# A change to a kernel

A Trainium2 kernel in Tile for eight cores. Each change is traced through the code before it is run; then its result is given, and at the end why.

## The inputs

From the reference program:

~~~python
kernel_name = 'mk_sandwich_d2_jaxref_r8_42716a'
~~~

The reference program's inputs, by name, type and shape, before any split over the cores:

~~~text
L0_attn_x: bfloat16 [1, 1024, 256]
L0_attn_Wq: bfloat16 [16, 256, 16]
L0_attn_bq: bfloat16 [16, 16]
L0_attn_Wk: bfloat16 [16, 256, 16]
L0_attn_bk: bfloat16 [16, 16]
L0_attn_Wv: bfloat16 [16, 256, 16]
L0_attn_bv: bfloat16 [16, 16]
L0_attn_Wo: bfloat16 [256, 256]
L0_attn_bo: bfloat16 [256]
L0_ffn_router_w: bfloat16 [32, 256]
L0_ffn_router_b: bfloat16 [32]
L0_ffn_gate_w: bfloat16 [32, 192, 256]
L0_ffn_up_w: bfloat16 [32, 192, 256]
L0_ffn_down_w: bfloat16 [32, 256, 192]
L0_ffn_shared_gate_w: bfloat16 [192, 256]
L0_ffn_shared_up_w: bfloat16 [192, 256]
L0_ffn_shared_down_w: bfloat16 [256, 192]
L1_attn_wq: bfloat16 [256, 256]
L1_attn_wk: bfloat16 [256, 256]
L1_attn_wv: bfloat16 [256, 256]
L1_attn_wo: bfloat16 [256, 256]
L1_ffn_w_norm: bfloat16 [256]
L1_ffn_w_router: bfloat16 [256, 32]
L1_ffn_w_gate: bfloat16 [32, 256, 176]
L1_ffn_w_up: bfloat16 [32, 256, 176]
L1_ffn_w_down: bfloat16 [32, 176, 256]
L1_ffn_sw_gate: bfloat16 [256, 704]
L1_ffn_sw_up: bfloat16 [256, 704]
L1_ffn_sw_down: bfloat16 [704, 256]
L1_ffn_w_shared_gate: bfloat16 [256, 1]
~~~

## The kernel

This version passes the check below.

~~~python
import numpy as np
import ml_dtypes
import concourse.tile as tile
from concourse import bass, mybir
F32 = mybir.dt.float32
BF = mybir.dt.bfloat16
HF = mybir.dt.float16
I32 = mybir.dt.int32
ALU = mybir.AluOpType
ACTF = mybir.ActivationFunctionType
AX = mybir.AxisListType
G8 = [list(range(8))]
ALLC = ("core_a", "core_b", "hbm")
def input_shard_spec():
    return {
        "L0_ffn_gate_w": (ALLC, None, None),
        "L0_ffn_up_w": (ALLC, None, None),
        "L0_ffn_down_w": (ALLC, None, None),
    }
def _tables():
    p = np.arange(128)
    per = np.zeros((8, 128, 272), np.float32)
    lt = np.zeros((8, 128, 8, 128), np.float32)
    inv = 10000.0 ** (-(np.arange(0, 16, 2, dtype=np.float32) / 16.0))
    strict = (p[:, None] < p[None, :]).astype(np.float32)
    eye = np.eye(128, dtype=np.float32)
    for r in range(8):
        ang = (8 * p + r).astype(np.float32)[None, :] * inv[(p % 16) // 2].astype(np.float32)[:, None]
        per[r, :, 16:144] = np.cos(ang)
        per[r, :, 144:272] = np.sin(ang) * np.where(p % 2 == 0, -1.0, 1.0)[:, None]
        rk, ik = p // 16, p % 16
        iq = np.arange(16)
        per[r, :, 0:16] = (ik[:, None] < iq[None, :]) | ((ik[:, None] == iq[None, :]) & (rk[:, None] <= r))
        for q in range(8):
            lt[r, :, q, :] = strict + (eye if q < r else 0.0)
    hm = (p[:, None] // 16 == np.arange(8)[None, :]).astype(np.float32)
    k = np.arange(1024)
    kt = 8 * (16 * (k // 128) + k % 16) + (k // 16) % 8
    qt = 8 * p[None, :] + np.arange(8)[:, None]
    neg = np.where(kt[None, None, :] <= qt[:, :, None], 0.0, -3e38).astype(ml_dtypes.bfloat16)
    return per, lt.reshape(8, 128, 1024).astype(ml_dtypes.bfloat16), eye, hm, neg
def kernel(tc: tile.TileContext, ins: dict, outs: list) -> None:
    nc = tc.nc
    V, S, P, T = nc.vector, nc.scalar, nc.gpsimd, nc.tensor
    per_np, lt_np, eye_np, hm_np, neg_np = _tables()
    neg_d = nc.inline_tensor(neg_np, name="t_neg")
    per_d = nc.inline_tensor(per_np, name="t_per")
    lt_d = nc.inline_tensor(lt_np, name="t_lt")
    eyeb_d = nc.inline_tensor(eye_np.astype(ml_dtypes.bfloat16), name="t_eyeb")
    eyef_d = nc.inline_tensor(eye_np, name="t_eyef")
    hm_d = nc.inline_tensor(hm_np.astype(ml_dtypes.bfloat16), name="t_hm")
    from contextlib import ExitStack
    with ExitStack() as es:
        cst = es.enter_context(tc.sbuf_pool(name="cst", bufs=1))
        wk = es.enter_context(tc.sbuf_pool(name="wk", bufs=1))
        drp = es.enter_context(tc.tile_pool(name="drp", bufs=1, space=bass.MemoryType.DRAM))
        psc = es.enter_context(tc.psum_pool(name="psc", bufs=2))
        psy = es.enter_context(tc.psum_pool(name="psy", bufs=1))
        psg = es.enter_context(tc.psum_pool(name="psg", bufs=3))
        XD = HF
        def ct(shape, dt, name, tag=None):
            return cst.tile(shape, dt, name=name, tag=tag or name)
        def after(later, earlier):
            tc.add_manual_dep(later.ins, earlier.ins.name, mybir.DependencyInfo(mybir.DependencyClass.NoSync, mybir.DependencyReason.DATA), reason="order")
            return later
        pid = nc.sync.partition_id()
        ld = nc.sync.dma_start
        lda = nc.scalar.dma_start
        x0 = ct([128, 256], BF, "x0")
        xsrc = ins["L0_attn_x"][0].rearrange("(i r) d -> i r d", r=8)
        ld(out=x0[:], in_=xsrc[:, bass.ds(pid, 1), :])
        eyeb = ct([128, 128], BF, "eyeb")
        lda(out=eyeb[:], in_=eyeb_d[:, :])
        wqkv0 = ct([128, 3, 16, 32], BF, "wqkv0")
        for k, nm, eng in ((1, "k", lda), (2, "v", ld), (0, "q", ld)):
            eng(out=wqkv0[:, k], in_=ins["L0_attn_W" + nm].rearrange("h (p c) d -> p h (c d)", p=128))
        bqk = ct([128, 2, 2], BF, "bqk")
        for k, nm in enumerate(("q", "k")):
            ld(out=bqk[:, k], in_=ins["L0_attn_b" + nm].rearrange("h d -> (h d)").rearrange("(c p) -> p c", p=128))
        bv = ct([128, 256], BF, "bv")
        ld(out=bv[:], in_=ins["L0_attn_bv"].rearrange("h d -> (h d)").partition_broadcast(128))
        hm = ct([128, 8], BF, "hm")
        ld(out=hm[:], in_=hm_d[:, :])
        per = ct([128, 272], F32, "per")
        ld(out=per[:], in_=per_d.rearrange("r p f -> p r f")[:, bass.ds(pid, 1), :])
        nat = ct([128, 6656], BF, "nat", tag="big")
        g_nat = nat[:, 0:1536].rearrange("p (q h) -> p q h", q=6)
        ld(out=g_nat, in_=ins["L0_ffn_gate_w"].rearrange("e i h -> (e i) h").rearrange("(q p) h -> p q h", p=128))
        u_nat = nat[:, 1536:3072].rearrange("p (q h) -> p q h", q=6)
        d_nat = nat[:, 3072:4608].rearrange("p (a e i) -> p a e i", a=2, e=4)
        wo0 = ct([128, 2, 256], BF, "wo0")
        bo0 = ct([1, 256], BF, "bo0")
        rw_nat = ct([32, 256], BF, "rw_nat")
        rb = ct([128, 32], BF, "rb")
        s_nat = ct([96, 2, 2, 256], BF, "s_nat")
        sd_nat = ct([128, 2, 192], BF, "sd_nat")
        a1_nat = nat[:, 4608:6656].rearrange("p (k a n) -> p k a n", k=4, a=2)
        def loads_l0b(dep):
            for el in (u_nat[0:1, 0, 0:1], d_nat[0:1, 0, 0, 0:1], d_nat[0:1, 1, 0, 0:1], wo0[0:1, 0, 0:1], rw_nat[0:1, 0:1], s_nat[0:1, 0, 0, 0:1], s_nat[0:1, 1, 0, 0:1], sd_nat[0:1, 0, 0:1], a1_nat[0:1, 0, 0, 0:1], a1_nat[0:1, 1, 0, 0:1]):
                P.tensor_copy(el, dep)
            ld(out=u_nat, in_=ins["L0_ffn_up_w"].rearrange("e i h -> (e i) h").rearrange("(q p) h -> p q h", p=128))
            for hc in range(2):
                ld(out=d_nat[:, hc], in_=ins["L0_ffn_down_w"][:, 128 * hc:128 * hc + 128, :].rearrange("e p i -> p e i"))
            ld(out=wo0[:], in_=ins["L0_attn_Wo"].rearrange("(c p) n -> p c n", p=128))
            ld(out=bo0[:], in_=ins["L0_attn_bo"].rearrange("(o n) -> o n", o=1))
            ld(out=rw_nat[:], in_=ins["L0_ffn_router_w"][:, :])
            ld(out=rb[:], in_=ins["L0_ffn_router_b"][:].partition_broadcast(128))
            ld(out=s_nat[:, 0], in_=ins["L0_ffn_shared_gate_w"].rearrange("(c p) h -> p c h", p=96))
            ld(out=s_nat[:, 1], in_=ins["L0_ffn_shared_up_w"].rearrange("(c p) h -> p c h", p=96))
            ld(out=sd_nat[:], in_=ins["L0_ffn_shared_down_w"].rearrange("(c p) i -> p c i", p=128))
            for k, nm in enumerate(("wq", "wk", "wv", "wo")):
                ld(out=a1_nat[:, k], in_=ins["L1_attn_" + nm].rearrange("(c p) n -> p c n", p=128))
        wg1 = ct([128, 32, 2, 176], BF, "wg1")
        wu1 = ct([128, 32, 2, 176], BF, "wu1")
        sg1 = ct([128, 2, 704], BF, "sg1")
        su1 = ct([128, 2, 704], BF, "su1")
        wd1 = ct([128, 50, 256], BF, "wd1")
        ltm = ct([128, 8, 128], BF, "ltm")
        wnb = ct([128, 256], BF, "wnb")
        wrb = ct([128, 2, 33], BF, "wrb")
        def gate_load(tile_elem, dep):
            P.tensor_copy(tile_elem, dep)
        def bulk_a(dep):
            gate_load(ltm[0:1, 0, 0:1], dep)
            gate_load(sg1[0:1, 0, 0:1], dep)
            gate_load(su1[0:1, 0, 0:1], dep)
            ld(out=ltm[:].rearrange("p a b -> p (a b)"), in_=lt_d.rearrange("r p f -> p r f")[:, bass.ds(pid, 1), :])
            ld(out=wnb[:], in_=ins["L1_ffn_w_norm"][:].partition_broadcast(128))
            ld(out=wrb[:, :, 0:32], in_=ins["L1_ffn_w_router"].rearrange("(p c) e -> p c e", p=128))
            ld(out=wrb[:, :, 32:33], in_=ins["L1_ffn_w_shared_gate"].rearrange("(p c) e -> p c e", p=128))
            ld(out=sg1[:], in_=ins["L1_ffn_sw_gate"].rearrange("(p c) f -> p c f", p=128))
            ld(out=su1[:], in_=ins["L1_ffn_sw_up"].rearrange("(p c) f -> p c f", p=128))
            bulk_q(wg1, "gate", 0, dep)
            bulk_q(wu1, "up", 0, dep)
            bulk_q(wg1, "gate", 1, dep)
            bulk_q(wu1, "up", 1, dep)
        def bulk_q(t, nm, q, dep):
            sl = slice(8 * q, 8 * q + 8)
            gate_load(t[0:1, 8 * q, 0, 0:1], dep)
            ld(out=t[:, sl].rearrange("p e c f -> p e (c f)"), in_=ins["L1_ffn_w_" + nm][sl].rearrange("e (p c) f -> p e (c f)", p=128))
        def bulk_b(dep):
            for q in (2, 3):
                bulk_q(wg1, "gate", q, dep)
                bulk_q(wu1, "up", q, dep)
        def bulk_c(dep):
            gate_load(wd1[0:1, 0, 0:1], dep)
            gate_load(wd1[0:1, 44, 0:1], dep)
            ld(out=wd1[:, 44:49], in_=ins["L1_ffn_sw_down"][0:640, :].rearrange("(q p) h -> p q h", p=128))
            ld(out=wd1[0:64, 49], in_=ins["L1_ffn_sw_down"][640:704, :])
            wd_flat = ins["L1_ffn_w_down"].rearrange("e f h -> (e f) h").rearrange("(q p) h -> p q h", p=128)
            for q in range(2):
                gate_load(wd1[0:1, 22 * q, 0:1], dep)
                ld(out=wd1[:, 22 * q:22 * q + 22], in_=wd_flat[:, 22 * q:22 * q + 22])
        mhalf = ct([128, 1], F32, "mhalf")
        P.memset(mhalf[:], -0.5)
        econ = ct([128, 33], F32, "econ")
        wqkr = ct([128, 2, 2, 16, 16], BF, "wqkr")
        Pt = [ct([128, 2, 8, 128], BF, f"Pt{j}") for j in range(8)]
        vaug = ct([128, 8, 16, 17], XD, "vaug")
        ones_row = ct([1, 128], BF, "ones_row")
        maskb = ct([128, 16], BF, "maskb")
        ones_col = ct([128, 1], BF, "ones_col")
        c31 = ct([128, 1], F32, "c31")
        okt = ct([128, 2], F32, "okt")
        mk = ct([128, 34], BF, "mk")
        mall = ct([128, 8, 34], BF, "mall")
        def reorder_w():
            S.copy(wqkr[:, 1], wqkv0[:, 1].rearrange("p h (c d) -> p c h d", c=2))
            S.copy(wqkr[:, 0], wqkv0[:, 0].rearrange("p h (c d) -> p c h d", c=2))
        def consts():
            P.memset(ones_row[:], 1.0)
            P.memset(ones_col[:], 1.0)
            P.memset(c31[:], 31.5)
            P.memset(mk[:, 32:34], 0.0)
            P.memset(econ[:], float(np.e))
            for j in range(1, 8):
                for c in range(2):
                    V.memset(Pt[j][:, c, :, 0:16 * j], 0.0)
            P.memset(vaug[:, :, :, 16:17], 1.0)
        def ln_stats(src, out=None):
            st = wk.tile([128, 6], F32, name="st")
            V.bn_stats(out=st[:], in_=src)
            mv = wk.tile([128, 2], F32, name="mv") if out is None else out
            V.bn_aggr(out=mv[:], in_=st[:])
            return mv
        def rsqrt(var, a, b, name):
            ve = wk.tile([128, 1], F32, name="ve")
            V.tensor_scalar(out=ve[:], in0=var, scalar1=a, scalar2=b, op0=ALU.mult, op1=ALU.add)
            r = wk.tile([128, 1], F32, name=name)
            P.tensor_tensor(out=r[:], in0=ve[:], in1=mhalf[:], op=ALU.pow)
            return r
        def res_ln(src, X, v, eps, name, A=None):
            ve = ct([128, 1], F32, "vE" + name)
            if A is None:
                V.tensor_scalar(out=ve[:], in0=v[:], scalar1=eps, scalar2=None, op0=ALU.add)
            mv = ln_stats(src)
            r = rsqrt(mv[:, 1:2], 1.0, 1e-5, "rstd")
            t = wk.tile([128, 256], F32, name="tc")
            V.tensor_scalar(out=t[:], in0=src, scalar1=mv[:, 0:1], scalar2=None, op0=ALU.subtract)
            scr = wk.tile([128, 256], F32, name="scr", tag="fb")
            sc_ = wk.tile([128, 1], F32, name="cov")
            V.scalar_tensor_tensor(out=scr[:], in0=t[:], scalar=1.0 / 128.0, in1=X[:], op0=ALU.mult, op1=ALU.mult, accum_out=sc_[:])
            a = wk.tile([128, 1], F32, name="va")
            V.scalar_tensor_tensor(out=a[:], in0=mv[:, 1:2], scalar=r[:, 0:1], in1=sc_[:], op0=ALU.mult, op1=ALU.add)
            v2 = ct([128, 1], F32, "v" + name)
            b = wk.tile([128, 1], F32, name="vb")
            if A is None:
                bi = V.scalar_tensor_tensor(out=b[:], in0=a[:], scalar=r[:, 0:1], in1=ve[:], op0=ALU.mult, op1=ALU.add)
            else:
                V.scalar_tensor_tensor(out=v2[:], in0=a[:], scalar=r[:, 0:1], in1=v[:], op0=ALU.mult, op1=ALU.add)
                bi = V.tensor_scalar(out=b[:], in0=v2[:], scalar1=A, scalar2=eps, op0=ALU.mult, op1=ALU.add)
            R = wk.tile([128, 1], F32, name="rstd2")
            P.tensor_tensor(out=R[:], in0=b[:], in1=mhalf[:], op=ALU.pow)
            X2 = ct([128, 256], F32, "X" + name)
            after(V.scalar_tensor_tensor(out=X2[:], in0=t[:], scalar=r[:, 0:1], in1=X[:], op0=ALU.mult, op1=ALU.add), bi)
            if A is None:
                V.scalar_tensor_tensor(out=v2[:], in0=a[:], scalar=r[:, 0:1], in1=v[:], op0=ALU.mult, op1=ALU.add)
            return X2, v2, R
        def pst(dt=F32, n=512):
            return psg.tile([128, n], dt, name="ps", tag="ps")
        wgT = ct([128, 2, 768], BF, "wgT")
        wuT = ct([128, 2, 768], BF, "wuT")
        dT = ct([128, 6, 256], BF, "dT")
        rwT = ct([128, 2, 32], BF, "rwT")
        sT = ct([128, 2, 384], BF, "sT")
        sdT = ct([96, 2, 256], BF, "sdT")
        a1T = ct([128, 4, 2, 256], BF, "a1T")
        a1S = ct([128, 2, 2, 256], BF, "a1S")
        cpy = [lambda o, i: V.tensor_copy(o, i), lambda o, i: S.copy(o, i)]
        ncp = [0]
        def evac(o, i):
            cpy[ncp[0] % 2](o, i)
            ncp[0] += 1
        def prep_gu(src, dst, ev):
            for cc in range(2):
                for q0 in (0, 3):
                    t = pst(BF, 1024)
                    for k in range(3):
                        T.transpose(t[:, 128 * k:128 * k + 128], src[:, q0 + k, 128 * cc:128 * cc + 128], eyeb[:])
                    ev(dst[:, cc, 128 * q0:128 * q0 + 384], t[:, 0:384])
        def prep_l0b():
            ev = evac = lambda o, i: V.tensor_copy(o, i)
            prep_gu(u_nat, wuT, ev)
            dn = d_nat.rearrange("p a e i -> p a (e i)")
            for q0 in (0, 3):
                t = pst(BF, 1024)
                for k in range(3):
                    for hc in range(2):
                        T.transpose(t[:, 256 * k + 128 * hc:256 * k + 128 * hc + 128], dn[:, hc, 128 * (q0 + k):128 * (q0 + k) + 128], eyeb[:])
                ev(dT[:, q0:q0 + 3].rearrange("p a b -> p (a b)"), t[:, 0:768])
            t = pst(BF, 1024)
            for cc in range(2):
                T.transpose(t[:, 32 * cc:32 * cc + 32], rw_nat[:, 128 * cc:128 * cc + 128], eyeb[0:32, 0:32])
            evac(rwT[:].rearrange("p a b -> p (a b)"), t[:, 0:64])
            t = pst(BF, 1024)
            for cc in range(2):
                for gu in range(2):
                    for ic in range(2):
                        o = cc * 384 + gu * 192 + ic * 96
                        T.transpose(t[:, o:o + 96], s_nat[:, gu, ic, 128 * cc:128 * cc + 128], eyeb[0:96, 0:96])
            evac(sT[:].rearrange("p a b -> p (a b)"), t[:, 0:768])
            t = pst(BF, 1024)
            for ic in range(2):
                for hc in range(2):
                    T.transpose(t[0:96, 256 * ic + 128 * hc:256 * ic + 128 * hc + 128], sd_nat[:, hc, 96 * ic:96 * ic + 96], eyeb[:])
            evac(sdT[:].rearrange("p a b -> p (a b)"), t[0:96, 0:512])
        def prep_l1():
            evac = lambda o, i: V.tensor_copy(o, i)
            for k in range(4):
                t = pst(BF, 1024)
                for ic in range(2):
                    for oc in range(2):
                        T.transpose(t[:, 256 * ic + 128 * oc:256 * ic + 128 * oc + 128], a1_nat[:, k, oc, 128 * ic:128 * ic + 128], eyeb[:])
                evac(a1T[:, k].rearrange("p a b -> p (a b)"), t[:, 0:512])
                if k < 2:
                    tv = t[:, 0:512].rearrange("p (m b) -> p m b", b=2)
                    sv = a1S[:, k].rearrange("p a b -> p (a b)").rearrange("p (m b) -> p m b", b=2)
                    for b in range(2):
                        evac(sv[:, :, b], tv[:, :, 1 - b])
        kT_own = [ct([128, 2, 128], BF, f"kTo{l}") for l in range(2)]
        v_own = [ct([128, 256], XD, f"vo{l}") for l in range(2)]
        kv = ct([128, 4096], BF, "kv")
        kT_all = [kv[:, 0:2048].rearrange("p (r c i) -> p r c i", r=8, c=2)] * 2
        v_all = [kv[:, 2048:4096].bitcast(XD).rearrange("p (j f) -> p j f", j=8)] * 2
        bqk32 = ct([128, 2, 2], F32, "bqk32")
        Qm = [ct([128, 8, 128], BF, f"Qm{c}") for c in range(2)]
        kTbf = ct([128, 2048], BF, "kTbf")
        kTb = [kTbf[:, 1024 * c:1024 * c + 1024].rearrange("p (j r a) -> p j r a", j=8, r=8) for c in range(2)]
        eyeh = ct([128, 128], XD, "eyeh")
        def transpose_x(xb, stride2):
            t = pst(XD, 1024)
            for cc in range(2):
                src = xb[:, cc::2] if stride2 else xb[:, 128 * cc:128 * cc + 128]
                T.transpose(t[:, 128 * cc:128 * cc + 128], src, eyeh[:])
            xT = wk.tile([128, 2, 128], XD, name="xT")
            V.tensor_copy(xT[:].rearrange("p a b -> p (a b)"), t[:, 0:256])
            return xT
        def fill(n, eye, rhs, t=None, behind=None):
            t = pst() if t is None else t
            for _ in range(n):
                mm = T.matmul(t[:, 0:256], lhsT=eye[:], rhs=rhs, start=True, stop=True)
                if behind is not None:
                    after(mm, behind)
        def proj(w, xT, kp):
            for c in range(2):
                for cc in range(2):
                    T.matmul(kp[:, 128 * c:128 * c + 128], lhsT=w[cc][:, 128 * c:128 * c + 128], rhs=xT[:, cc], start=cc == 0, stop=cc == 1)
            return kp[:, 0:256].rearrange("p (c t) -> p c t", c=2)
        def rope(out, kp, ks):
            t1 = wk.tile([128, 2, 128], F32, name="rt1", tag="fa")
            t2 = wk.tile([128, 2, 128], F32, name="rt2", tag="fb")
            V.tensor_tensor(out=t1[:], in0=kp, in1=per[:, 16:144].unsqueeze(1).to_broadcast([128, 2, 128]), op=ALU.mult)
            V.tensor_tensor(out=t2[:], in0=ks, in1=per[:, 144:272].unsqueeze(1).to_broadcast([128, 2, 128]), op=ALU.mult)
            V.tensor_tensor(out=out, in0=t1[:], in1=t2[:], op=ALU.add)
        mv0 = ct([128, 2], F32, "mv0")
        X0 = ct([128, 256], F32, "X0")
        v0 = ct([128, 1], F32, "v0")
        def exact_heads(l, yv):
            msk = kv[:, 0:1024]
            pb = kv[:, 1024:2048]
            pT = kv[:, 2048:3072].rearrange("p (j q) -> p j q", j=8)
            sm = Pt[0][:].rearrange("p c h q -> p (c h q)").bitcast(F32)
            ld(out=msk, in_=neg_d.rearrange("r p f -> p r f")[:, bass.ds(pid, 1), :])
            for h in range(16):
                c = h // 8
                sc = psc.tile([128, 2, 512], F32, name="sc")
                for g in range(2):
                    T.matmul(sc[:, g], lhsT=Qm[c][:, h % 8, :], rhs=kTb[c][:, 4 * g:4 * g + 4].rearrange("p j r a -> p (j r a)"), start=True, stop=True)
                V.scalar_tensor_tensor(out=sm, in0=sc[:].rearrange("p g k -> p (g k)"), scalar=0.25, in1=msk, op0=ALU.mult, op1=ALU.add)
                mx = wk.tile([128, 1], F32, name="mx")
                V.tensor_reduce(out=mx[:], in_=sm, axis=AX.X, op=ALU.max)
                V.tensor_scalar(out=mx[:], in0=mx[:], scalar1=-1.0, scalar2=None, op0=ALU.mult)
                S.activation(pb, sm, ACTF.Exp, bias=mx[:, 0:1], scale=1.0)
                t = pst(BF, 1024)
                for j in range(8):
                    T.transpose(t[:, 128 * j:128 * j + 128], pb[:, 128 * j:128 * j + 128], eyeb[:])
                V.tensor_copy(pT.rearrange("p j q -> p (j q)"), t[:])
                for j in range(8):
                    T.matmul(yv[:, h, :], lhsT=pT[:, j], rhs=vaug[:, j, h, :], start=j == 0, stop=j == 7, skip_group_check=True)
        def attention(l, X, v, R, exact):
            xb = wk.tile([128, 256], XD, name="xb")
            if l == 0:
                ln_stats(x0[:], mv0)
                R = rsqrt(mv0[:, 1:2], 1.0, 1e-5, "rstd")
                V.tensor_scalar(out=xb[:], in0=x0[:], scalar1=mv0[:, 0:1], scalar2=R[:, 0:1], op0=ALU.subtract, op1=ALU.mult)
            else:
                V.tensor_scalar(out=xb[:], in0=X[:], scalar1=R[:, 0:1], scalar2=None, op0=ALU.mult)
            if l == 0 and not exact:
                reorder_w()
            xT = transpose_x(xb, l == 0)
            def bank():
                return psc.tile([128, 2, 512], F32, name="sc")[:, 0]
            w0 = [[wqkr[:, k, cc].rearrange("p h d -> p (h d)") for cc in range(2)] for k in range(2)]
            w1 = [[a1T[:, k, cc] for cc in range(2)] for k in range(2)]
            ws = [[a1S[:, k, cc] for cc in range(2)] for k in range(2)]
            kp = proj((w0, w1)[l][1], xT, bank())
            ks = proj(ws[1], xT, bank()) if l == 1 else None
            vp = pst()
            for cc in range(2):
                T.matmul(vp[:, 0:256], lhsT=xT[:, cc], rhs=wqkv0[:, 2, :, 16 * cc:16 * cc + 16] if l == 0 else a1T[:, 2, cc, :], start=cc == 0, stop=cc == 1)
            qp = proj((w0, w1)[l][0], xT, pst())
            qs = proj(ws[0], xT, pst()) if l == 1 else None
            if l == 0:
                V.tensor_tensor(out=kT_own[l][:], in0=kp, in1=bqk[:, 1].unsqueeze(2).to_broadcast([128, 2, 128]), op=ALU.add)
                V.tensor_tensor(out=v_own[l][:], in0=vp[:, 0:256], in1=bv[:], op=ALU.add)
            else:
                rope(kT_own[l][:], kp, ks)
                S.copy(v_own[l][:], vp[:, 0:256])
            with tc.collective(replica_groups=G8, shared_outs=[kT_all[l], v_all[l]], sems=2) as cc_:
                s0, s1 = cc_.sems
                i0 = cc_.remote_dma_broadcast_einops(kT_all[l].rearrange("p r c i -> p r (c i)"), kT_own[l][:].rearrange("p c i -> p (c i)"), remote_sem=s0, repeat="R p f -> S p R f")
                i1 = cc_.remote_dma_broadcast_einops(v_all[l], v_own[l][:], remote_sem=s1, repeat="R (j a) f -> S (R a) j f", sizes={"a": 16})
                cc_.wait_inc(s0, i0, acquire=[kT_all[l]])
                cc_.wait_inc(s1, i1, acquire=[v_all[l]])
            if l == 1:
                fill(0 if exact else 12, eyeh, xT[:].rearrange("p a b -> p (a b)"))
            qr = wk.tile([128, 2, 128], BF, name="qr")
            if l == 0:
                S.copy(bqk32[:], bqk[:])
                for c in range(2):
                    S.activation(qr[:, c], qp[:, c], ACTF.Identity, bias=bqk32[:, 0, c:c + 1], scale=1.0)
                if not exact:
                    prep_gu(g_nat, wgT, S.copy)
            else:
                rope(qr[:], qp, qs)
            for c in range(2):
                (V, P)[c].tensor_tensor(out=Qm[c][:], in0=qr[:, c].unsqueeze(1).to_broadcast([128, 8, 128]), in1=hm[:].unsqueeze(2).to_broadcast([128, 8, 128]), op=ALU.mult)
            if l == 0:
                S.copy(maskb[:], per[:, 0:16])
            for c in range(2):
                V.tensor_copy(kTb[c].rearrange("p j r a -> p r j a"), kT_all[l][:, :, c, :].rearrange("p r (j a) -> p r j a", j=8))
            V.tensor_copy(vaug[:, :, :, 0:16], v_all[l].rearrange("p j (h d) -> p j h d", h=16))
            if exact:
                pass
            elif l == 0:
                loads_l0b(vaug[0:1, 0, 0, 0:1])
                bulk_a(vaug[0:1, 0, 0, 0:1])
            else:
                bulk_c(vaug[0:1, 0, 0, 0:1])
            if l == 0 and not exact:
                V.tensor_scalar(out=X0[:], in0=x0[:], scalar1=mv0[:, 0:1], scalar2=None, op0=ALU.subtract)
                V.tensor_copy(v0[:], mv0[:, 1:2])
            y = psy.tile([128, 512], F32, name="y")
            yv = y[:, 0:272].rearrange("p (h d) -> p h d", h=16)
            units = [(j, (c,)) for c in range(2) for j in range(4)] + [(j, (0, 1)) for j in range(4, 8)]
            def score(j, cs):
                nq = 128 - 16 * j
                sc = psc.tile([128, 2, 512], F32, name="sc")
                pt = Pt[j][:, cs[0]:cs[-1] + 1]
                if len(cs) == 1:
                    for hh in range(2):
                        mm = T.matmul(sc[:, hh, 0:4 * nq], lhsT=kTb[cs[0]][:, j].rearrange("p r a -> p (r a)"), rhs=Qm[cs[0]][:, 4 * hh:4 * hh + 4, 16 * j:128], start=True, stop=True)
                    for_out = pt[:, 0].rearrange("p (a b) q -> p a b q", a=2)[:, :, :, 16 * j:128]
                    S.activation(for_out, sc[:, :, 0:4 * nq].rearrange("p a (b q) -> p a b q", b=4), ACTF.Exp, scale=0.25)
                else:
                    for c in cs:
                        mm = T.matmul(sc[:, c, 0:8 * nq], lhsT=kTb[c][:, j].rearrange("p r a -> p (r a)"), rhs=Qm[c][:, :, 16 * j:128], start=True, stop=True)
                    S.activation(pt[:, :, :, 16 * j:128], sc[:, :, 0:8 * nq].rearrange("p a (b q) -> p a b q", b=8), ACTF.Exp, scale=0.25)
                dg = pt[:, :, :, 16 * j:16 * j + 16].rearrange("p c h q -> p (c h) q")
                V.tensor_tensor(out=dg, in0=dg, in1=maskb[:].unsqueeze(1).to_broadcast([128, 8 * len(cs), 16]), op=ALU.mult)
                return mm
            def av(j, cs, first=False, last=False):
                for c in cs:
                    for h in range(8):
                        T.matmul(yv[:, 8 * c + h, :], lhsT=Pt[j][:, c, h, :], rhs=vaug[:, j, 8 * c + h, :], start=first and h == 0, stop=last and c == 1 and h == 7, skip_group_check=True)
            if exact:
                exact_heads(l, yv)
            else:
                ft = pst()
                for n, (j, cs) in enumerate(units):
                    mm = score(j, cs)
                    fill(1, eyeb, qr[:].rearrange("p a b -> p (a b)"), ft, mm)
                    if n >= 2:
                        av(*units[n - 2], first=n == 2)
                av(*units[-2])
                av(*units[-1], last=True)
                if l == 0:
                    prep_l0b()
                    prep_l1()
            rz = wk.tile([128, 16, 1], F32, name="rz")
            V.reciprocal(rz[:], yv[:, :, 16:17])
            yb = wk.tile([128, 16, 16], XD, name="yb")
            ybi = V.tensor_tensor(out=yb[:], in0=yv[:, :, 0:16], in1=rz[:].to_broadcast([128, 16, 16]), op=ALU.mult)
            if not exact:
                zc = wk.tile([128, 16, 1], F32, name="zc")
                after(V.tensor_scalar(out=zc[:], in0=yv[:, :, 16:17], scalar1=1e-25, scalar2=1e30, op0=ALU.max, op1=ALU.min), ybi)
                V.scalar_tensor_tensor(out=zc[:], in0=zc[:], scalar=1.0, in1=yv[:, :, 16:17], op0=ALU.mult, op1=ALU.is_equal, accum_out=okt[:, l:l + 1])
            yT = transpose_x(yb[:].rearrange("p h d -> p (h d)"), False)
            ao = pst()
            if l == 0:
                T.matmul(ao[:, 0:256], lhsT=ones_row[:], rhs=bo0[:], start=True, stop=False)
            for cc in range(2):
                T.matmul(ao[:, 0:256], lhsT=yT[:, cc], rhs=wo0[:, cc] if l == 0 else a1T[:, 3, cc], start=(l == 1 and cc == 0), stop=cc == 1)
            if l == 0:
                fill(0 if exact else 15, eyeh, yT[:].rearrange("p a b -> p (a b)"))
            if l == 1:
                fill(0 if exact else 19, eyeh, yT[:].rearrange("p a b -> p (a b)"))
            if l == 0:
                return res_ln(ao[:, 0:256], X, v, 1e-5, "a0")
            return res_ln(ao[:, 0:256], X, v, 1e-11, "a1", A=1.0 + 1e-6)
        hii = [None]
        def split_transpose(xc, rstd, wnb_):
            s2 = wnb_ is not None
            parts = [wk.tile([128, 256], BF, name=n) for n in ("hi", "lopart")]
            xw = xc
            if s2:
                xw = wk.tile([128, 256], F32, name="xw", tag="fb")
                V.tensor_tensor(out=xw[:], in0=xc[:], in1=wnb_, op=ALU.mult)
            hi = V.tensor_scalar(out=parts[0][:], in0=xw[:], scalar1=rstd[:, 0:1], scalar2=None, op0=ALU.mult)
            outs_ = [ct([128, 2, 128], BF, f"xT{c}") for c in "bl"]
            ev = [S.copy, S.copy] if s2 else [V.tensor_copy, S.copy]
            def turn(n):
                t = pst(BF, 1024)
                for cc in range(2):
                    T.transpose(t[:, 128 * cc:128 * cc + 128], parts[n][:, cc::2] if s2 else parts[n][:, 128 * cc:128 * cc + 128], eyeb[:])
                return ev[n](outs_[n][:].rearrange("p a b -> p (a b)"), t[:, 0:256])
            e0 = turn(0)
            lo = V.scalar_tensor_tensor(out=parts[1][:], in0=xw[:], scalar=rstd[:, 0:1], in1=parts[0][:], op0=ALU.mult, op1=ALU.subtract)
            after(lo, hi if s2 else e0)
            turn(1)
            hii[0] = lo
            return outs_
        def logits(xTb, xTl, w, n):
            lg = pst()
            for k, xx in enumerate((xTb, xTl)):
                for cc in range(2):
                    T.matmul(lg[:, 0:n], lhsT=xx[:, cc], rhs=w[:, cc, 0:n], start=k == 0 and cc == 0, stop=k == 1 and cc == 1)
            return lg
        def moe0(X, v, R, exact):
            xTb, xTl = split_transpose(X, R, None)
            xg = ct([128, 8, 2, 128], BF, "xg", tag="xg")
            c_own = ct([128, 32], BF, "c_own")
            c_rT = drp.tile([4, 8, 128], BF, name="c_rT")
            lg = logits(xTb, xTl, rwT, 32)
            fill(16, eyeb, xTb[:].rearrange("p a b -> p (a b)"))
            lo = wk.tile([128, 32], F32, name="lo")
            V.tensor_tensor(out=lo[:], in0=lg[:, 0:32], in1=rb[:], op=ALU.add)
            m8 = wk.tile([128, 8], F32, name="m8")
            V.max(out=m8[:], in_=lo[:])
            nm = wk.tile([128, 1], F32, name="nm")
            V.tensor_scalar(out=nm[:], in0=m8[:, 0:1], scalar1=-1.0, scalar2=None, op0=ALU.mult)
            ex = wk.tile([128, 33], F32, name="ex")
            S.activation(ex[:, 0:32], lo[:], ACTF.Exp, bias=nm[:, 0:1], scale=1.0)
            w_ = wk.tile([128, 32], F32, name="w_")
            zs = wk.tile([128, 1], F32, name="zs")
            V.scalar_tensor_tensor(out=w_[:], in0=lo[:], scalar=m8[:, 3:4], in1=ex[:, 0:32], op0=ALU.is_ge, op1=ALU.mult, accum_out=zs[:])
            rz = wk.tile([128, 1], F32, name="rz1")
            V.reciprocal(rz[:], zs[:])
            V.tensor_scalar(out=c_own[:], in0=w_[:], scalar1=rz[:, 0:1], scalar2=1.8, op0=ALU.mult, op1=ALU.mult)
            with tc.collective(replica_groups=G8, shared_outs=[xg[:]], sems=1) as cc_:
                (s0,) = cc_.sems
                i0 = cc_.remote_dma_broadcast_einops(xg[:].rearrange("p r c i -> p r (c i)"), xTb[:].rearrange("p c i -> p (c i)"), remote_sem=s0, repeat="R p f -> S p R f")
                cc_.wait_inc(s0, i0, acquire=[xg[:]])
            cb = kv[:].rearrange("p (e t) -> p e t", e=4)
            def send_c(g):
                t = pst(BF, 1024)
                after(T.transpose(t[0:32, 0:128], c_own[:], eyeb[:]), g)
                c_T = ct([32, 128], BF, "c_T")
                V.tensor_copy(c_T[:], t[0:32, 0:128])
                with tc.collective(replica_groups=G8, shared_outs=[c_rT[:]], sems=1) as cc_:
                    (s1,) = cc_.sems
                    i1 = cc_.remote_dma_broadcast_einops(c_rT[:], c_T[:], remote_sem=s1, rearrange="R (S e) i -> S e R i", sizes={"e": 4})
                    cc_.wait_inc(s1, i1, acquire=[c_rT[:]])
                for e in range(4):
                    ld(out=cb[:, e], in_=c_rT[e].rearrange("r i -> (r i)").partition_broadcast(128))
                if not exact:
                    bulk_b(cb[0:1, 3, 0:1])
            hT = ct([128, 6, 1024], BF, "hT", tag="big")
            sgl = [None]
            warm0 = wk.tile([128, 1], F32, name="warm0")
            def gu(n, q):
                sl = slice(512 * n, 512 * n + 512)
                sc = psc.tile([128, 2, 512], F32, name="sc")
                for k, w in enumerate((wgT, wuT)):
                    for cc in range(2):
                        mm = T.matmul(sc[:, k], lhsT=w[:, cc, 128 * q:128 * q + 128], rhs=xg[:, 4 * n:4 * n + 4, cc, :], start=cc == 0, stop=cc == 1)
                sgt = wk.tile([128, 512], BF, name="sgt", bufs=2)
                if n == 0 and q == 0:
                    S.activation(sgt[:, 0:1], ex[:, 0:1], ACTF.Silu)
                S.activation(sgt[:], sc[:, 0], ACTF.Silu)
                sgl[0] = sgt
                V.tensor_tensor(out=hT[:, q, sl], in0=sc[:, 1], in1=sgt[:], op=ALU.mult)
                return mm
            def scale(n, q):
                sl = slice(512 * n, 512 * n + 512)
                e0 = (128 * q) // 192
                if q % 3 == 1:
                    for k in range(2):
                        V.tensor_tensor(out=hT[64 * k:64 * k + 64, q, sl], in0=hT[64 * k:64 * k + 64, q, sl], in1=cb[64 * k:64 * k + 64, e0 + k, sl], op=ALU.mult)
                else:
                    V.tensor_tensor(out=hT[:, q, sl], in0=hT[:, q, sl], in1=cb[:, e0, sl], op=ALU.mult)
            yo = kTbf[:].rearrange("p (r f) -> p r f", r=8)
            def down(r):
                dp = pst()
                for q in range(6):
                    T.matmul(dp[:, 0:256], lhsT=hT[:, q, 128 * r:128 * r + 128], rhs=dT[:, q], start=q == 0, stop=q == 5)
                evac(yo[:, r], dp[:, 0:256])
            g = gu(0, 0)
            send_c(g)
            g = gu(0, 1)
            sp = pst()
            for cc in range(2):
                after(T.matmul(sp[:, 0:384], lhsT=xTb[:, cc], rhs=sT[:, cc], start=cc == 0, stop=cc == 1), g)
            ssg = wk.tile([128, 192], BF, name="ssg")
            S.activation(ssg[:], sp[:, 0:192], ACTF.Silu)
            hs = wk.tile([128, 192], BF, name="hs")
            V.tensor_tensor(out=hs[:], in0=sp[:, 192:384], in1=ssg[:], op=ALU.mult)
            t = pst(BF, 1024)
            for ic in range(2):
                T.transpose(t[0:96, 128 * ic:128 * ic + 128], hs[:, 96 * ic:96 * ic + 96], eyeb[:])
            hsT = wk.tile([96, 2, 128], BF, name="hsT")
            V.tensor_copy(hsT[:].rearrange("p a b -> p (a b)"), t[0:96, 0:256])
            so = psy.tile([128, 512], F32, name="y")
            for ic in range(2):
                T.matmul(so[:, 0:256], lhsT=hsT[:, ic], rhs=sdT[:, ic], start=ic == 0, stop=False, skip_group_check=True)
            for q in range(2, 6):
                gu(0, q)
            for q in range(6):
                gu(1, q)
                scale(0, q)
            for q in range(6):
                scale(1, q)
            for r in range(8):
                down(r)
            fill(16, eyeb, yo[:, 7])
            rcv = ct([128, 8, 256], BF, "rcv", tag="xg")
            with tc.collective(replica_groups=G8, shared_outs=[rcv[:]], sems=1) as cc_:
                (s0,) = cc_.sems
                i0 = cc_.remote_dma_broadcast_einops(rcv[:], yo, remote_sem=s0, rearrange="R p S f -> S p R f")
                cc_.wait_inc(s0, i0, acquire=[rcv[:]])
            for r in range(8):
                T.matmul(so[:, 0:256], lhsT=eyeb[:], rhs=rcv[:, r], start=False, stop=r == 7, skip_group_check=True)
            fill(12, eyeb, rcv[:, 7])
            S.activation(warm0[:], sgl[0][0:128, 0:1], ACTF.Exp)
            return res_ln(so[:, 0:256], X, v, 1e-5, "m0")
        def moe1(X, v, R, exact):
            inp = ct([128, 256], F32, "inp")
            warm1 = wk.tile([128, 1], F32, name="warm1")
            if not exact:
                V.scalar_tensor_tensor(out=mk[:, 32:33], in0=okt[:, 0:1], scalar=okt[:, 1:2], in1=c31[:], op0=ALU.add, op1=ALU.is_lt)
            xTb, xTl = split_transpose(X, R, wnb[:])
            hall = ct([128, 5632], BF, "hall", tag="big")
            lg = logits(xTb, xTl, wrb, 33)
            m8 = wk.tile([128, 8], F32, name="m8")
            V.max(out=m8[:], in_=lg[:, 0:32])
            nm = wk.tile([128, 1], F32, name="nm")
            V.tensor_scalar(out=nm[:], in0=m8[:, 0:1], scalar1=-1.0, scalar2=None, op0=ALU.mult)
            mki = V.tensor_scalar(out=mk[:, 0:32], in0=lg[:, 0:32], scalar1=m8[:, 3:4], scalar2=None, op0=ALU.is_ge)
            with tc.collective(replica_groups=G8, shared_outs=[mall[:]], sems=1) as cc_:
                (s0,) = cc_.sems
                i0 = cc_.remote_dma_broadcast_einops(mall[:], mk[:], remote_sem=s0, repeat="R p f -> S p R f")
                cc_.wait_inc(s0, i0, acquire=[mall[:]])
            ex = wk.tile([128, 33], F32, name="ex")
            zs = wk.tile([128, 1], F32, name="zs")
            S.activation(ex[:, 0:32], lg[:, 0:32], ACTF.Exp, bias=nm[:, 0:1], scale=1.0, accum_out=zs[:])
            exi = S.activation(ex[:, 32:33], lg[:, 32:33], ACTF.Exp, scale=-1.0)
            wsil = S.activation(warm1[:], ex[:, 0:1], ACTF.Silu)
            rstd = rsqrt(v[:], 1.0, 1e-5, "rstd")
            after(V.tensor_scalar(out=inp[:], in0=X[:], scalar1=rstd[:, 0:1], scalar2=None, op0=ALU.mult), mki)
            gs = ct([128, 1], F32, "gs")
            V.tensor_scalar(out=gs[:], in0=ex[:, 32:33], scalar1=1.0, scalar2=None, op0=ALU.add)
            V.reciprocal(gs[:], gs[:])
            rz = wk.tile([128, 1], F32, name="rz1")
            V.reciprocal(rz[:], zs[:])
            w1 = wk.tile([128, 32], F32, name="w1")
            V.tensor_scalar(out=w1[:], in0=ex[:, 0:32], scalar1=rz[:, 0:1], scalar2=None, op0=ALU.mult)
            V.tensor_tensor(out=w1[:], in0=w1[:], in1=mk[:, 0:32], op=ALU.mult)
            pos = pst()
            for r in range(8):
                posm = T.matmul(pos[:, 0:32], lhsT=ltm[:, r], rhs=mall[:, r, 0:32], start=r == 0, stop=r == 7)
            wf = ct([128, 32], F32, "wf")
            V.scalar_tensor_tensor(out=wf[:], in0=pos[:, 0:32], scalar=128.0, in1=w1[:], op0=ALU.is_lt, op1=ALU.mult)
            acc = psy.tile([128, 512], F32, name="y")
            hs1 = ct([128, 6, 128], BF, "hs1")
            late = [2, 3]
            def shared(k0, k1, g, u):
                for k in range(k0, k1):
                    m = 64 if k == 5 else 128
                    for sc, w in ((g, sg1), (u, su1)):
                        for cc in range(2):
                            o = 128 * (k - k0)
                            T.matmul(sc[0:m, o:o + 128], lhsT=w[:, cc, 128 * k:128 * k + m], rhs=xTb[:, cc], start=cc == 0, stop=cc == 1)
                th = wk.tile([128, 512], BF, name=f"th{k0}")
                for p, a, b in ((128, k0, min(k1, 5)), (64, 5, k1)):
                    if b <= a:
                        continue
                    c0, c1 = 128 * (a - k0), 128 * (b - k0)
                    after(S.activation(th[0:p, c0:c1], g[0:p, c0:c1], ACTF.Silu), wsil)
                    V.tensor_tensor(out=hs1[0:p, a:b].rearrange("p a b -> p (a b)"), in0=th[0:p, c0:c1], in1=u[0:p, c0:c1], op=ALU.mult)
            def shared_down():
                for k in range(6):
                    m = 64 if k == 5 else 128
                    T.matmul(acc[:, 256:512], lhsT=hs1[0:m, k], rhs=wd1[0:m, 44 + k], start=k == 0, stop=k == 5, skip_group_check=True)
                V.scalar_tensor_tensor(out=inp[:], in0=acc[:, 256:512], scalar=gs[:, 0:1], in1=inp[:], op0=ALU.mult, op1=ALU.add)
                hl = ct([128, 2, 256], BF, "hl")
                V.tensor_copy(hl[:, 0], inp[:])
                V.tensor_tensor(out=hl[:, 1], in0=inp[:], in1=hl[:, 0], op=ALU.subtract)
                for k in range(2):
                    T.matmul(acc[:, 0:256], lhsT=eyeb[:], rhs=hl[:, k], start=False, stop=False, skip_group_check=True)
            def unit(u):
                sc = psc.tile([128, 2, 512], F32, name="sc")
                for k in range(2):
                    for cc in range(2):
                        w = (wg1, wu1)[k][:, 2 * (u - 2):2 * (u - 2) + 2, cc, :]
                        mm = T.matmul(sc[:, k, 0:352], lhsT=xTb[:, cc], rhs=w, start=cc == 0, stop=cc == 1)
                        if u == 4 and k == 0 and cc == 0:
                            after(mm, posm)
                sgt = wk.tile([128, 352], BF, name="sg1t", bufs=2)
                S.activation(sgt[:], sc[:, 0, 0:352], ACTF.Silu)
                if u in late:
                    V.tensor_tensor(out=hall[:, 352 * (u - 2):352 * (u - 1)], in0=sc[:, 1, 0:352], in1=sgt[:], op=ALU.mult)
                    return
                for k in range(2):
                    e = 2 * (u - 2) + k
                    V.scalar_tensor_tensor(out=hall[:, 176 * e:176 * e + 176], in0=sc[:, 1, 176 * k:176 * k + 176], scalar=wf[:, e:e + 1], in1=sgt[:, 176 * k:176 * k + 176], op0=ALU.mult, op1=ALU.mult)
            def late_scale(u):
                for e in (2 * (u - 2), 2 * (u - 2) + 1):
                    V.tensor_scalar(out=hall[:, 176 * e:176 * e + 176], in0=hall[:, 176 * e:176 * e + 176], scalar1=wf[:, e:e + 1], scalar2=None, op0=ALU.mult)
            def chunks(k0, last=False):
                t = pst(BF, 1024)
                for k in range(4):
                    T.transpose(t[:, 128 * k:128 * k + 128], hall[:, 128 * (k0 + k):128 * (k0 + k) + 128], eyeb[:])
                ht = wk.tile([128, 4, 128], BF, name="ht", bufs=3)
                evac(ht[:].rearrange("p a b -> p (a b)"), t[:, 0:512])
                for k in range(4):
                    T.matmul(acc[:, 0:256], lhsT=ht[:, k], rhs=wd1[:, k0 + k], start=False, stop=last and k == 3, skip_group_check=True)
            sA = psc.tile([128, 2, 512], F32, name="sc")
            shared(0, 4, sA[:, 0], sA[:, 1])
            nxt = 0
            for u in range(2, 18):
                unit(u)
                if u == 2:
                    sB = pst()
                    shared(4, 6, sB[:, 0:256], sB[:, 256:512])
                if u == 5:
                    shared_down()
                if u == late[-1]:
                    for w in late:
                        late_scale(w)
                for _ in range(1 if u < 8 else 2):
                    if u > late[-1] and 128 * (nxt + 4) <= 352 * (u - 3):
                        chunks(nxt)
                        nxt += 4
            while nxt < 44:
                chunks(nxt, last=nxt == 40)
                nxt += 4
            xm = wk.tile([128, 256], F32, name="xm")
            V.tensor_scalar(out=xm[:], in0=X[:], scalar1=mv0[:, 0:1], scalar2=None, op0=ALU.add)
            fo = ct([128, 256], BF, "fo")
            mv = ln_stats(acc[:, 0:256])
            r = rsqrt(mv[:, 1:2], 1.0, 1e-5, "rstd")
            t = wk.tile([128, 256], F32, name="tc")
            V.tensor_scalar(out=t[:], in0=acc[:, 0:256], scalar1=mv[:, 0:1], scalar2=None, op0=ALU.subtract)
            V.scalar_tensor_tensor(out=fo[:], in0=t[:], scalar=r[:, 0:1], in1=xm[:], op0=ALU.mult, op1=ALU.add)
            return fo
        osrc = outs[0][0].rearrange("(i r) d -> i r d", r=8)
        def network(exact):
            st_ = attention(0, X0, v0, None, exact)
            st_ = moe0(*st_, exact)
            st_ = attention(1, *st_, exact)
            fo = moe1(*st_, exact)
            fall = ct([128, 8, 256], BF, "fall", tag="xg")
            with tc.collective(replica_groups=G8, shared_outs=[fall[:]], sems=2) as cc_:
                inc = [cc_.remote_dma_broadcast_einops(fall[64 * k:64 * k + 64], fo[64 * k:64 * k + 64], remote_sem=cc_.sems[k], repeat="R p f -> S p R f") for k in range(2)]
                for k in range(2):
                    cc_.wait_inc(cc_.sems[k], inc[k], acquire=[fall[64 * k:64 * k + 64]])
            for k in range(2):
                nc.sync.dma_start(out=osrc[64 * k:64 * k + 64], in_=fall[64 * k:64 * k + 64])
        consts()
        V.tensor_copy(eyeh[:], eyeb[:])
        network(False)
        fp = pst()
        T.matmul(fp[0:1, 0:8], lhsT=ones_col[:], rhs=mall[:, :, 32], start=True, stop=True)
        flag = ct([1, 1], I32, "flag")
        nbad = wk.tile([1, 1], F32, name="nbad")
        V.tensor_reduce(out=nbad[:], in_=fp[0:1, 0:8], axis=AX.X, op=ALU.add)
        V.tensor_copy(flag[:], nbad[:])
        rv = nc.values_load(flag[0:1, 0:1], min_val=0, max_val=1024)
        with tc.If(rv != 0):
            network(True)
~~~

## The check

Each version is built for the chip and then run in the instruction-level simulator with its race detector on. The run must end, and the outputs must be finite and agree with the reference within bounds. A version can fail by a data race, a semaphore race, a deadlock, NaN or inf, wrong values, a read of memory that it has not written, or a refusal by the build. The simulator fills memory that was never written with NaN and refuses most reads of bytes that still belong to an earlier tile. Tile gives a tile its slot at its first write; tiles of one tag take their slots in the order in which the code first writes them, while other ready work may be reordered; a deadlock over slots is found when the kernel is built.

## Change 1, to the kernel above

~~~diff
--- before.py
+++ after.py
@@ -372,8 +372,8 @@
                 i1 = cc_.remote_dma_broadcast_einops(v_all[l], v_own[l][:], remote_sem=s1, repeat="R (j a) f -> S (R a) j f", sizes={"a": 16})
                 cc_.wait_inc(s0, i0, acquire=[kT_all[l]])
                 cc_.wait_inc(s1, i1, acquire=[v_all[l]])
-            if l == 1:
-                fill(0 if exact else 12, eyeh, xT[:].rearrange("p a b -> p (a b)"))
+            if not exact:
+                fill(12 if l else 8, eyeh, xT[:].rearrange("p a b -> p (a b)"))
             qr = wk.tile([128, 2, 128], BF, name="qr")
             if l == 0:
                 S.copy(bqk32[:], bqk[:])
@@ -445,6 +445,9 @@
                 zc = wk.tile([128, 16, 1], F32, name="zc")
                 after(V.tensor_scalar(out=zc[:], in0=yv[:, :, 16:17], scalar1=1e-25, scalar2=1e30, op0=ALU.max, op1=ALU.min), ybi)
                 V.scalar_tensor_tensor(out=zc[:], in0=zc[:], scalar=1.0, in1=yv[:, :, 16:17], op0=ALU.mult, op1=ALU.is_equal, accum_out=okt[:, l:l + 1])
+            if l == 1:
+                warm1 = wk.tile([128, 1], F32, name="warm1")
+                S.activation(warm1[:], yb[:, 0, 0:1], ACTF.Silu)
             yT = transpose_x(yb[:].rearrange("p h d -> p (h d)"), False)
             ao = pst()
             if l == 0:
@@ -595,7 +598,6 @@
             return res_ln(so[:, 0:256], X, v, 1e-5, "m0")
         def moe1(X, v, R, exact):
             inp = ct([128, 256], F32, "inp")
-            warm1 = wk.tile([128, 1], F32, name="warm1")
             if not exact:
                 V.scalar_tensor_tensor(out=mk[:, 32:33], in0=okt[:, 0:1], scalar=okt[:, 1:2], in1=c31[:], op0=ALU.add, op1=ALU.is_lt)
             xTb, xTl = split_transpose(X, R, wnb[:])
@@ -604,7 +606,7 @@
             m8 = wk.tile([128, 8], F32, name="m8")
             V.max(out=m8[:], in_=lg[:, 0:32])
             nm = wk.tile([128, 1], F32, name="nm")
-            V.tensor_scalar(out=nm[:], in0=m8[:, 0:1], scalar1=-1.0, scalar2=None, op0=ALU.mult)
+            V.tensor_scalar(out=nm[:], in0=m8[:, 0:1], scalar1=-0.125, scalar2=None, op0=ALU.mult)
             mki = V.tensor_scalar(out=mk[:, 0:32], in0=lg[:, 0:32], scalar1=m8[:, 3:4], scalar2=None, op0=ALU.is_ge)
             with tc.collective(replica_groups=G8, shared_outs=[mall[:]], sems=1) as cc_:
                 (s0,) = cc_.sems
@@ -612,14 +614,18 @@
                 cc_.wait_inc(s0, i0, acquire=[mall[:]])
             ex = wk.tile([128, 33], F32, name="ex")
             zs = wk.tile([128, 1], F32, name="zs")
-            S.activation(ex[:, 0:32], lg[:, 0:32], ACTF.Exp, bias=nm[:, 0:1], scale=1.0, accum_out=zs[:])
-            exi = S.activation(ex[:, 32:33], lg[:, 32:33], ACTF.Exp, scale=-1.0)
-            wsil = S.activation(warm1[:], ex[:, 0:1], ACTF.Silu)
+            exi = S.activation(ex[:, 0:32], lg[:, 0:32], ACTF.Tanh, bias=nm[:, 0:1], scale=0.125)
+            gs = ct([128, 1], F32, "gs")
+            S.activation(ex[:, 32:33], lg[:, 32:33], ACTF.Tanh, scale=0.5)
+            V.tensor_scalar(out=gs[:], in0=ex[:, 32:33], scalar1=0.5, scalar2=0.5, op0=ALU.mult, op1=ALU.add)
+            den = wk.tile([128, 32], F32, name="den")
+            V.tensor_scalar(out=den[:], in0=ex[:, 0:32], scalar1=-1.0, scalar2=1.0, op0=ALU.mult, op1=ALU.add)
+            V.reciprocal(den[:], den[:])
+            V.scalar_tensor_tensor(out=ex[:, 0:32], in0=ex[:, 0:32], scalar=1.0, in1=den[:], op0=ALU.add, op1=ALU.mult)
+            V.tensor_tensor(out=ex[:, 0:32], in0=ex[:, 0:32], in1=ex[:, 0:32], op=ALU.mult)
+            V.scalar_tensor_tensor(out=ex[:, 0:32], in0=ex[:, 0:32], scalar=1.0, in1=ex[:, 0:32], op0=ALU.mult, op1=ALU.mult, accum_out=zs[:])
             rstd = rsqrt(v[:], 1.0, 1e-5, "rstd")
             after(V.tensor_scalar(out=inp[:], in0=X[:], scalar1=rstd[:, 0:1], scalar2=None, op0=ALU.mult), mki)
-            gs = ct([128, 1], F32, "gs")
-            V.tensor_scalar(out=gs[:], in0=ex[:, 32:33], scalar1=1.0, scalar2=None, op0=ALU.add)
-            V.reciprocal(gs[:], gs[:])
             rz = wk.tile([128, 1], F32, name="rz1")
             V.reciprocal(rz[:], zs[:])
             w1 = wk.tile([128, 32], F32, name="w1")
@@ -632,7 +638,7 @@
             V.scalar_tensor_tensor(out=wf[:], in0=pos[:, 0:32], scalar=128.0, in1=w1[:], op0=ALU.is_lt, op1=ALU.mult)
             acc = psy.tile([128, 512], F32, name="y")
             hs1 = ct([128, 6, 128], BF, "hs1")
-            late = [2, 3]
+            late = [2, 3, 4, 5]
             def shared(k0, k1, g, u):
                 for k in range(k0, k1):
                     m = 64 if k == 5 else 128
@@ -645,12 +651,12 @@
                     if b <= a:
                         continue
                     c0, c1 = 128 * (a - k0), 128 * (b - k0)
-                    after(S.activation(th[0:p, c0:c1], g[0:p, c0:c1], ACTF.Silu), wsil)
+                    S.activation(th[0:p, c0:c1], g[0:p, c0:c1], ACTF.Silu)
                     V.tensor_tensor(out=hs1[0:p, a:b].rearrange("p a b -> p (a b)"), in0=th[0:p, c0:c1], in1=u[0:p, c0:c1], op=ALU.mult)
             def shared_down():
                 for k in range(6):
                     m = 64 if k == 5 else 128
-                    T.matmul(acc[:, 256:512], lhsT=hs1[0:m, k], rhs=wd1[0:m, 44 + k], start=k == 0, stop=k == 5, skip_group_check=True)
+                    T.matmul(acc[:, 256:512], lhsT=hs1[0:m, k], rhs=wd1[0:m, 44 + k], start=False, stop=k == 5, skip_group_check=True)
                 V.scalar_tensor_tensor(out=inp[:], in0=acc[:, 256:512], scalar=gs[:, 0:1], in1=inp[:], op0=ALU.mult, op1=ALU.add)
                 hl = ct([128, 2, 256], BF, "hl")
                 V.tensor_copy(hl[:, 0], inp[:])
@@ -663,7 +669,7 @@
                     for cc in range(2):
                         w = (wg1, wu1)[k][:, 2 * (u - 2):2 * (u - 2) + 2, cc, :]
                         mm = T.matmul(sc[:, k, 0:352], lhsT=xTb[:, cc], rhs=w, start=cc == 0, stop=cc == 1)
-                        if u == 4 and k == 0 and cc == 0:
+                        if u == 7 and k == 0 and cc == 0:
                             after(mm, posm)
                 sgt = wk.tile([128, 352], BF, name="sg1t", bufs=2)
                 S.activation(sgt[:], sc[:, 0, 0:352], ACTF.Silu)
@@ -683,16 +689,16 @@
                 ht = wk.tile([128, 4, 128], BF, name="ht", bufs=3)
                 evac(ht[:].rearrange("p a b -> p (a b)"), t[:, 0:512])
                 for k in range(4):
-                    T.matmul(acc[:, 0:256], lhsT=ht[:, k], rhs=wd1[:, k0 + k], start=False, stop=last and k == 3, skip_group_check=True)
-            sA = psc.tile([128, 2, 512], F32, name="sc")
-            shared(0, 4, sA[:, 0], sA[:, 1])
+                    T.matmul(acc[:, 0:256], lhsT=ht[:, k], rhs=wd1[:, k0 + k], start=k0 + k == 0, stop=last and k == 3, skip_group_check=True)
             nxt = 0
             for u in range(2, 18):
                 unit(u)
-                if u == 2:
+                if u == 3:
+                    shared(0, 4, pst(), pst())
+                if u == 4:
                     sB = pst()
                     shared(4, 6, sB[:, 0:256], sB[:, 256:512])
-                if u == 5:
+                if u == 9:
                     shared_down()
                 if u == late[-1]:
                     for w in late:
@@ -705,7 +711,7 @@
                 chunks(nxt, last=nxt == 40)
                 nxt += 4
             xm = wk.tile([128, 256], F32, name="xm")
-            V.tensor_scalar(out=xm[:], in0=X[:], scalar1=mv0[:, 0:1], scalar2=None, op0=ALU.add)
+            after(V.tensor_scalar(out=xm[:], in0=X[:], scalar1=mv0[:, 0:1], scalar2=None, op0=ALU.add), mki)
             fo = ct([128, 256], BF, "fo")
             mv = ln_stats(acc[:, 0:256])
             r = rsqrt(mv[:, 1:2], 1.0, 1e-5, "rstd")
~~~

### Trace

1. The diff, hunk by hunk.
- `attention`, fill: layer 0 gains `fill(8, eyeh, xT)`, one more `ps` tile (psg, 3 slots). The exact run skips the fill.
- `attention`, `warm1`: a [128,1] Silu of `yb` at l == 1; its old place in `moe1` goes.
- `nm` is scaled by -0.125. `ex` and `gs` are rebuilt from Tanh with a new wk tile `den` [128,32] F32.
- `late` becomes [2,3,4,5], and the `after(mm, posm)` edge moves to u == 7.
- `wsil` and the edge on it go.
- `start` on `acc` (psy, one bank) moves from `shared_down` to the first matmul of `chunks(0)`.
- `shared(0,4)` moves from a psc tile to two `pst()` at u == 3, `shared(4,6)` to u == 4, `shared_down` to u == 9.
- `xm` gets `after(..., mki)`.

2. Fill at layer 0. `eyeh` is written by `V.tensor_copy(eyeh[:], eyeb[:])` before `network(False)`, and `xT` by `transpose_x`. Both are HF. Order of `ps` first writes: transpose tile, `vp`, `qp`, fill tile. The fill tile takes the transpose tile's slot, which its `V.tensor_copy` frees. The next `prep_gu` tile takes the slot of `vp`, freed by the `v_own` add. Neither reader waits on a later `ps` tile. Closed.

3. `warm1`. `yb[:, 0, 0:1]` is [128,1], written whole by the V multiply that yields `ybi`. The output is F32 in SBUF and nobody reads it. `after(..., wsil)` was the only use of `wsil`, and both the definition and the use are gone, so no name is left undefined. Closed.

4. Does the Tanh chain give exp? With x = lg − max, `ex` = tanh(0.125·lg − 0.125·max) = tanh(x/8). `den` = 1/(1 − t). `(t + 1)·den` = e^(x/4). The `tensor_tensor` square gives e^(x/2), and the last instruction, `(ex·1.0)·ex`, gives e^x and its sum in `zs`. `w_` in `moe0` uses the same accumulate form. At x = 0, t = 0 and `den` = 1. For x ≤ 0, t ≤ 0, so 1 − t lies in [1,2] and no division by zero is possible. At x = −16, t ≈ −0.964 and 1 + t ≈ 0.036, so a last-place error stays near 1e-6 relative. The Trainium skill's page on ScalarE activation LUTs gives tanh a 4 ULP generation budget against 400 for exp.

5. `gs` = 0.5·tanh(y/2) + 0.5 is the sigmoid of y, equal to the old 1/(1 + e^−y). `gs` is defined before `shared_down` reads it. Column 32 of `ex` is written by its own activation, apart from the in-place updates of columns 0:32. All in-place operands coincide exactly, so no partial overlap arises; both V inputs start at partition 0. Closed.

6. Space. Added up with each tile padded to 32 bytes per partition: cst comes to 193984 (wg1 and wu1 45056, Pt 32768, wd1 25600, "big" 13312, kv 8192, the rest 69056). wk before the change comes to about 18208. Together that is 212192; `den` adds 128, giving 212320. About 212,800 bytes are usable, so about 500 bytes remain by this sum. It is tight, but it fits; `warm1` only moves.

7. Slots of `ps` in `moe1`: turn 0, turn 1, `lg`, `pos`, `g`, `u`, `sB`, chunk tiles. `shared(0, 4, pst(), pst())` first writes `g`, then `u`. `g` follows `pos`, so it waits for the mask collective. `pos` takes turn 0's slot, `g` turn 1's, `u` that of `lg` (read by V.max, mask and two Tanh), `sB` that of `pos` (read by `wf`). `wf` needs `w1`, from `ex`, `rz`, `mk`; none of these wait on units or shared. The first chunk tile takes `g`'s slot after the V product into `hs1`. No cycle.

8. The edge at u == 7: units 2 to 5 write `hall` without `wf`, so they can run before `pos`. Unit 6's V products need `wf`, hence `pos`. Unit 7's first matmul comes after `posm`. psc's two slots: unit 7 takes unit 5's, which Silu and the plain product free without `wf`. `posm` needs nothing from unit 7. Closed.

9. Which data do the chunks read? `late_scale` runs after unit 5 for u = 2..5, covering experts 0 to 7. At u = 6: 512 ≤ 1056, so `chunks(0)`; u = 7: 1024 ≤ 1408, `chunks(4)`; u = 8: 1536 ≤ 1760, `chunks(8)`, and then 2048 > 1760. u = 9 calls `shared_down` first, then `chunks(12)` (2048 ≤ 2112). The tail ends with `chunks(40)`. 16·352 = 5632 = 44·128, so each column is used once and scaled once, late or in its unit.

10. Bits in `acc`. `start=k0 + k == 0` holds only for the first matmul of `chunks(0)`, on columns 0:256 and 128 partitions. The Trainium skill's PSUM page says that such a matmul clears the bits of the whole 2 KiB bank in the quadrants written. `shared_down` at u = 9 with `start=False` then overwrites 256:512 at k = 0 and adds for k = 1..5; k = 5 has 64 rows of contraction but still 128 output partitions. The `hl` matmuls find the bits of 0:256 set and add. `ln_stats` reads 0:256 after everything.

11. Could `shared_down` be moved ahead of `chunks(0)`, since the byte ranges are disjoint? Then it would add to stale data, and the later start would drop nothing but bits. Tile's dependency tracking is by bank within a tensor, and two TensorE instructions there keep queue order; both ranges lie in the one bank of `acc`. Matmuls complete in program order, by the Trainium skill's TensorE page. On that the order `chunks(0)`, `shared_down` stands. The V read of 256:512 against neighbouring chunk matmuls is a two-engine pair in that bank, which is serialized.

12. Within `shared(0,4)` each 128-column group ends (cc = 1) before the next start in its bank, and `g` and `u` are separate banks. A later start clears bits, not data. In `sB`, `g` and `u` share a bank, but each cc pair still closes first. `hs1` blocks 0..3 are written by the first call and 4..5 by the second, before `shared_down`. Closed.

13. `after(xm, mki)` joins two V instructions, `mki` earlier in the code, and `mki` needs nothing from `xm`. In the exact run `mki` is rebuilt by the same call. Closed.

14. Weighing: no step left a fault. The riskiest access is the first `shared_down` matmul with `start=False`; it is closed by `start=k0 + k == 0` issued at u = 6 and by bank-level order. Lesser risks are wrong values if that order failed, and the small SBUF margin of step 6. The forecast is a pass.

Verdict before the run: it passes the check (chance of passing: 80 in 100).

### Result

The version passed the check.

## Why change 1 passed

A near version read memory that it had not written, or went out of bounds:

~~~text
concourse.bass_interp.WorkerFailure: Worker process crashed during simulation: 1 (exit code 1), 2 (exit code 1), 3 (exit code 1), 4 (exit code 1), 5 (exit code 1), 6 (exit code 1), 7 (exit code 1), 8 (exit code 1)
Worker 1 raised RuntimeError: Attempt to read data for psum tensor y_1414 (id: 98) accessed memory that's potentially conflicting with
- y_1085 (line 403, id: 77)
(The other workers' errors are in this exception's `raised`, and on stderr.)
~~~

From that version to this one:

~~~diff
--- before.py
+++ after.py
@@ -657,5 +657,5 @@
                 for k in range(6):
                     m = 64 if k == 5 else 128
-                    T.matmul(acc[:, 256:512], lhsT=hs1[0:m, k], rhs=wd1[0:m, 44 + k], start=k == 0, stop=k == 5, skip_group_check=True)
+                    T.matmul(acc[:, 256:512], lhsT=hs1[0:m, k], rhs=wd1[0:m, 44 + k], start=False, stop=k == 5, skip_group_check=True)
                 V.scalar_tensor_tensor(out=inp[:], in0=acc[:, 256:512], scalar=gs[:, 0:1], in1=inp[:], op0=ALU.mult, op1=ALU.add)
                 hl = ct([128, 2, 256], BF, "hl")
@@ -690,5 +690,5 @@
                 evac(ht[:].rearrange("p a b -> p (a b)"), t[:, 0:512])
                 for k in range(4):
-                    T.matmul(acc[:, 0:256], lhsT=ht[:, k], rhs=wd1[:, k0 + k], start=False, stop=last and k == 3, skip_group_check=True)
+                    T.matmul(acc[:, 0:256], lhsT=ht[:, k], rhs=wd1[:, k0 + k], start=k0 + k == 0, stop=last and k == 3, skip_group_check=True)
             nxt = 0
             for u in range(2, 18):
~~~

`acc` is one psy bank that attention's `y` held before. Line 403 counts to `y = psy.tile(...)` in `attention`. By the PSUM skill page, a matmul without the start flag adds where a bit is set, and a start clears the bits of the whole bank over its quadrants. So, with no memset of `acc` to 0.0 first, the first matmul into `acc` must carry the start.

By the loop, `chunks(0)` comes at u == 6 and `shared_down` at u == 9. The near version kept `start=k == 0` in `shared_down` and `start=False` in `chunks`. Its first matmul into `acc` therefore accumulates on columns that attention's matmuls had set. The message reports this: a read for `y_1414` of bytes that belong to `y_1085`, likely layer 1's `y`. Had it run on, the later start would have cleared the bits of 0:256, and the `hl` matmul would have overwritten the first three chunk groups (not run).

Here `start=k0 + k == 0` opens the bank. `shared_down` with `start=False` finds the bits of 256:512 clear, overwrites at k = 0 and adds after. In the kernel before the change, `shared_down` ran at u == 5 ahead of `chunks(0)` in the same trip, so its start came first and `chunks` could use `start=False`.

On a chip. No chip run of this version is shown, and a pass in the simulator leaves that open.

The trace in hindsight. The forecast was right. Step 10 decided it, with step 9 supplying the order: `chunks(0)` at u == 6, `shared_down` at u == 9. Step 11 is false in part: moved ahead, `shared_down` would not simply "add to stale data". Layer 1's attention start clears the bank and its matmuls set only columns 0:272, so it would add on 256:272 and overwrite 272:512. Nor would the later start "drop nothing but bits": `shared_down` also puts `hl` into 0:256, so the ranges are not disjoint, and the first matmul of `chunks(0)` would overwrite that sum. The totals of step 6 recount to 193984 and 18208, and the result settles the doubt about space. It also settles, at the build, that the slot order of steps 2, 7 and 8 does not deadlock. Step 7 names the wrong release for the first chunk tile: the last reader of `g` is the Silu into `th`, while the V product into `hs1` reads `th` and `u` and so frees the slot of `u`. No step rested on a left-out line.

To carry over. When a change moves the matmul that opens a PSUM bank shared by groups that are open at once in the same quadrants, work out which matmul is now issued first in that bank and check that it alone carries the start. While the earlier group is still to be added to, the later group in disjoint columns of the same quadrants must go without it.
